# A change to a kernel

A Trainium2 kernel in raw Bass. Each change is traced through the code before it is run; then its result is given, and at the end why.

## The kernel

This version passes the check below. Parts that the changes do not touch are left out, as marked.

~~~python
from contextlib import ExitStack
import concourse.bass as bass
import numpy as np
from concourse import mybir
F32, R32, BF16 = mybir.dt.float32, mybir.dt.float32r, mybir.dt.bfloat16
ALU = mybir.AluOpType
ACT = mybir.ActivationFunctionType
AX = mybir.AxisListType
P = 128
IMAGES, SIDE, D = 8, 16, 256
SEQ = SIDE * SIDE
TOKENS = IMAGES * SEQ
TILES = TOKENS // P
KD = D // P
HEADS, DH = 16, 16
BLOCK = 512
# ... lines 17 to 21 left out
ROW = D + 4
TOP, PACK4 = 4, 2 * P
PAIRS = [(0, 0), (1, 0), (2, 0), (0, 1), (1, 1), (0, 2)]
STACK = len(PAIRS) * DH
SHIFT = 2
RING = 3
class Phase:
    def __init__(self, nc, name):
        self.nc, self.name, self.ctx, self.sems = nc, name, ExitStack(), []
    def sem(self, name):
        s = self.ctx.enter_context(self.nc.semaphore(f"{self.name}_{name}"))
        self.sems.append(s)
        return s
    def sbuf(self, name, shape, dt=F32):
        return self.ctx.enter_context(self.nc.sbuf_tensor(f"{self.name}_{name}", shape, dt))
# ... lines 37 to 48 left out
        self.eng, self.sem, self.n = eng, sem, 0
# ... lines 50 to 56 left out
        last = eng.matmul(out, lhs(a, k), rhs(b, k), start=i == 0, stop=i == len(terms) - 1)
# ... lines 58 to 60 left out
        last = eng.matmul(out, lhs(k), rhs(k), start=k == 0, stop=k == n_k - 1)
# ... lines 62 to 68 left out
def normalise(nc, G, name, norm, loads=(), splits=(), rests=True, stats_there=False, eps=1e-5):
    X, U, RT, ident, ps = G["X"], G["U"], G["RT"], G["ident"], G["psum"]
# ... lines 71 to 178 left out
        self.kind, self.phase = kind, Phase(nc, name)
        sb, sem = self.phase.sbuf, self.phase.sem
# ... lines 181 to 195 left out
def project(nc, G, name, jobs, scr_v=None, stacks=None):
    RT, QF, KF, ps = G["RT"], G["QF"], G["KF"], G["psum"]
    with Phase(nc, name) as ph:
# ... lines 199 to 224 left out
        with nc.Block() as block:
            @block.sync
            def _(sp):
                for n in range(STEPS):
                    _, _, vt, scr_q, scr_k, block = part_of(n)
                    tokens = slice(block * BLOCK, (block + 1) * BLOCK)
# ... lines 231 to 252 left out
            def _(pe):
                for n in range(STEPS):
                    W = part_of(n)[0]["raw"]
# ... lines 256 to 274 left out
            def _(act):
                for n in range(STEPS):
                    W = part_of(n)[0]
# ... lines 278 to 329 left out
def attend(nc, G, name, kind, vt, scr_q, scr_k, wo, bo=None, stacks=None, scr_v=None, scr_r=None, by_columns=False, stats=False):
    X, U, ident, ps, masks = G["X"], G["U"], G["ident"], G["psum"], G["mask"]
    softmax, rel, rows = kind != "linear", kind == "rel", kind == "rows"
    K = STACK + SHIFT if softmax else STACK
    PR = 8
    UNITS = 16
# ... lines 336 to 339 left out
    with Phase(nc, name) as ph:
        QS = ph.sbuf("q_stack", [P, RING, HEADS, SEQ], BF16) if rows else stacks.q
# ... lines 342 to 358 left out
        S = {n: ph.sem(n) for n in names}
# ... lines 360 to 382 left out
        with nc.Block() as block:
            @block.sync
            def _(sp):
# ... lines 386 to 402 left out
                def place_max(b, half):
# ... lines 404 to 406 left out
                    for part in range(2):
                        row = QS[STACK + part:STACK + part + 1, b % RING, half * 8:half * 8 + 8, :]
# ... lines 409 to 623 left out
            def _(dve):
# ... lines 625 to 635 left out
                def maxima(b, u):
                    dve.wait_ge(S["s_done"], index(b, UNITS, u + 1))
                    dve.tensor_reduce(MX[:, u // 8, :, u % 8], s_bank(u), AX.X, ALU.max).then_inc(S["s_used"], 1)
                def split_max(b, half, first=False):
# ... lines 640 to 643 left out
                    dve.tensor_scalar(MR[:, half, 0, :], bank, -1.0, None, ALU.mult).then_inc(S["neg_hi"], 1)
# ... lines 645 to 647 left out
                def mask(b, u):
                    dve.wait_ge(S["st_done"], index(b, TURNS, u // 2 + 1))
                    dve.tensor_tensor(PB[:, u % PR:u % PR + 2, :, 0:P], st_bank(u),
                                      masks[:].unsqueeze(1).to_broadcast([P, 2, 2, P]), ALU.mult).then_inc(S["probs"], 1)
                def normalise_context(b, t):
# ... lines 653 to 655 left out
                    if softmax:
                        dve.reciprocal(IV[:, t, :], src[:, :, DH]).then_inc(S["inv_ready"], 1)
                        dve.wait_ge(S["inv_ready"], index(b, 2, t + 1))
                        dve.tensor_tensor(dst, src[:, :, 0:DH], IV[:, t, :].unsqueeze(2).to_broadcast([P, HEADS, DH]),
                                          ALU.mult).then_inc(S["cn_ready"], 1)
                    else:
                        dve.tensor_copy(dst, src[:, :, 0:DH]).then_inc(S["cn_ready"], 1)
                def add_out(b):
                    dve.wait_ge(S["out_done"], b + 2)
                    dst = (U if rows else X)[:, bass.ds(2 * b, 2), :]
                    dve.tensor_tensor(dst, ps[:, 6, :].rearrange("p (t n) -> p t n", t=2), dst,
                                      ALU.add).then_inc(S["x_ready"], 1)
                    if stats:
                        dve.wait_ge(S["x_ready"], b + 2)
                        for t in range(2):
                            row = G["stats"][:, bass.ds(2 * b + t, 1), :].rearrange("p o n -> p (o n)")
                            src = (U if rows else X)[:, bass.ds(2 * b + t, 1), :].rearrange("p o n -> p (o n)")
                            dve.bn_stats(row, src).then_inc(S["stats"], 1)
# ... lines 674 to 748 left out
def attend_linear(nc, G, name, vt, scr_q, scr_k, wo, by_columns=False):
    X, ps, masks = G["X"], G["psum"], G["mask"]
    RING = 3
    PAIRS_OF = HEADS // 2
    HALF = HEADS // 2
    with Phase(nc, name) as ph:
        QS = ph.sbuf("q_stack", [P, RING, HEADS, SEQ], BF16)
# ... lines 756 to 763 left out
        S = {n: ph.sem(n) for n in names}
# ... lines 765 to 774 left out
        with nc.Block() as block:
# ... lines 776 to 786 left out
            def _(pe):
                def scores(b, p):
# ... lines 789 to 794 left out
                    for u in range(2):
                        for t in range(2):
                            tokens = slice(t * P, (t + 1) * P)
# ... lines 798 to 848 left out
            def _(dve):
                def add_out(b):
                    dve.wait_ge(S["out_done"], b + 1)
                    dst = X[:, 2 * b:2 * b + 2, :]
                    dve.tensor_tensor(dst, ps[:, 6, :].rearrange("p (t n) -> p t n", t=2), dst, ALU.add).then_inc(S["x_ready"], 1)
                for b in range(IMAGES):
                    for p in range(PAIRS_OF):
# ... lines 856 to 858 left out
                        dve.tensor_tensor(PB[:, 2 * p:2 * p + 2], st_bank(p),
                                          masks[:].unsqueeze(1).to_broadcast([P, 2, 2, P]), ALU.mult).then_inc(S["masked"], 1)
# ... lines 861 to 878 left out
def relative(nc, G, name, rel_h, rel_w, scr_r):
    QF, ps = G["QF"], G["psum"]
    with Phase(nc, name) as ph:
# ... lines 882 to 887 left out
        zeroed, done, ready = ph.sem("zeroed"), ph.sem("done"), ph.sem("ready")
# ... lines 889 to 891 left out
        UNITS = [(axis, t) for axis in range(2) for t in range(KD)]
        HALVES = 2 * len(UNITS)
# ... lines 894 to 903 left out
        with nc.Block() as block:
            @block.sync
            def _(sp):
                sp.wait_ge(zeroed, 2)
                for axis, table in enumerate((rel_h, rel_w)):
                    for j in range(8):
                        rows = slice(j * DH, (j + 1) * DH)
                        sp.dma_start(T[rows, axis, :, rows], table).then_inc(placed[axis], 16)
# ... lines 912 to 916 left out
                for s in spilled:
                    sp.wait_ge(s, 16 * HALVES // SLOTS)
            @block.tensor
            def _(pe):
                for u, (axis, t) in enumerate(UNITS):
                    pe.wait_ge(placed[axis], 16 * 8)
                    for g in range(4):
# ... lines 924 to 929 left out
                        last.then_inc(done, 1)
            @block.scalar
            def _(act):
                for u, (axis, t) in enumerate(UNITS):
                    if u >= 2:
                        act.wait_ge(rest1, 2 * (u - 1))
                    for g in range(4):
                        act.wait_ge(done, 4 * u + g + 1)
# ... lines 938 to 966 left out
def route(nc, G, name, wg, bias, n_exp, top, first_col, softmax, scr_g=None, packs=None, pack=PACK, halves=True):
    RT, GW, ident, ps = G["RT"], G["GW"], G["ident"], G["psum"]
    with Phase(nc, name) as ph:
# ... lines 970 to 979 left out
        loaded, done, ready, turned, chain, shifted, exped = (
            ph.sem(s) for s in ("loaded", "done", "ready", "turned", "chain", "shifted", "exped"))
# ... lines 982 to 984 left out
        masked, counted = ph.sem("masked"), ph.sem("counted")
# ... lines 986 to 996 left out
        GT = ph.sbuf("gates_t", [cols, TOKENS]) if scr_g is not None else None
        full = [P, TILES, n_exp, n_exp]
        with nc.Block() as block:
            @block.sync
            def _(sp):
# ... lines 1002 to 1004 left out
                if scr_g is not None:
                    sp.wait_ge(gates_ready, BLOCKS)
                    sp.dma_start(scr_g, GT[:]).then_inc(spilled, 16)
                    sp.wait_ge(spilled, 16)
            @block.tensor
            def _(pe):
                pe.wait_ge(loaded, 16 * (1 + (bias is not None)))
                for n in range(BLOCKS):
# ... lines 1013 to 1015 left out
                    last.then_inc(done, 1)
# ... lines 1017 to 1021 left out
                if packs:
# ... lines 1023 to 1028 left out
                    pe.matmul(ps[:, 6, 0:n], G["ones"][:], mask, start=True, stop=True).then_inc(counted, 1)
# ... lines 1030 to 1037 left out
            def _(act):
                for n in range(BLOCKS):
                    act.wait_ge(done, n + 1)
# ... lines 1041 to 1044 left out
                if scr_g is not None:
                    for n in range(BLOCKS):
                        act.wait_ge(gates_turned, n + 1)
                        act.activation(GT[:, n * BLOCK:(n + 1) * BLOCK], ps[0:cols, n, :], ACT.Copy).then_inc(gates_ready, 1)
            @block.vector
            def _(dve):
# ... lines 1051 to 1070 left out
                if packs:
                    link(dve.tensor_copy(MB[:], MK[:]))
                    dve.sem_inc(masked, 1)
                    dve.wait_ge(counted, 1)
# ... lines 1075 to 1114 left out
                    link(dve.tensor_reduce(G["gate_of_rank"][:, k, :], PK[:], AX.X, ALU.add))
# ... lines 1116 to 1119 left out
def shared(nc, G, name, w, n_exp, n_h, n_rest, rest, scr_g, scr_x, packs):
    X, U, RT, GW, ps = G["X"], G["U"], G["RT"], G["GW"], G["psum"]
# ... lines 1122 to 1129 left out
    UX = G["x_rows"]
# ... lines 1131 to 1134 left out
    def tiles(e):
# ... lines 1136 to 1140 left out
    with Phase(nc, name) as ph:
# ... lines 1142 to 1146 left out
        S = {n: ph.sem(n) for n in names}
        numbered, scattered = ph.sem("numbered"), ph.sem("scattered")
        ids = ph.sbuf("ids", [P, TILES], mybir.dt.int32)
# ... lines 1150 to 1155 left out
        with nc.Block() as block:
            @block.sync
            def _(sp):
                sp.dma_start(WR[:], w[n_exp]).then_inc(S["loaded"], 16)
                per_tile = P // rest
                for e in range(n_exp):
                    m, j = divmod(e, per_tile)
                    end = P if j == per_tile - 1 or e == n_exp - 1 else (j + 1) * rest
                    row = scr_g[e:e + 1, :].rearrange("o n -> (o n)").partition_broadcast(end - j * rest)
                    sp.dma_start(gates_of(m)[j * rest:end], row).then_inc(S["gates_loaded"], 16)
                sp.wait_ge(scattered, 16 * TOP * TILES)
            @block.tensor
            def _(pe):
# ... lines 1169 to 1175 left out
                def use_hidden(e, r, n, m):
                    s = slot(e, n, m)
                    pe.wait_ge(S["g_lo"], tile(e, n, m) + 1)
                    for t in range(TT):
                        if m == 0:
                            pe.wait_ge(S["added"], (e * BLOCKS + n) * TT + t + 1)
                        for i, (a, b) in enumerate(((0, 0), (0, 1), (1, 0))):
                            last = pe.matmul(ps[:, 4 + t, 0:D], GS[:, a, s, t * P:(t + 1) * P], down(r, b, m),
                                             start=m == 0 and i == 0, stop=m == tiles(e) - 1 and i == 2)
                        last.then_inc(S["used"], 1)
                def steps(e, r, n, before):
                    for m in range(tiles(e)):
# ... lines 1188 to 1190 left out
                        elif before:
                            use_hidden(*before, tiles(before[0]) - LAG + m)
# ... lines 1193 to 1201 left out
                for m in range(tiles(last_expert) - LAG, tiles(last_expert)):
                    use_hidden(last_expert, last_expert % 2, BLOCKS - 1, m)
            @block.scalar
            def _(act):
                def steps(e, r, n, splits):
                    for m in range(tiles(e)):
# ... lines 1208 to 1211 left out
                        if m == LAG - 1 and splits:
                            if not (isinstance(e, int) and e == 0):
                                act.wait_ge(S["used"], e * (BLOCKS * n_h * TT))
                            act.wait_ge(S["loaded"], e * 16 + 16)
                            q = slice(n * PART, (n + 1) * PART)
# ... lines 1217 to 1223 left out
            def _(dve):
                dve.sem_inc(S["hidden"], 2)
                dve.sem_inc(S["added"], TT)
                def add_out(e, n):
                    column = 0 if n_rest and is_last(e) else e
                    for t in range(TT):
                        dve.wait_ge(S["used"], (tile(e, n, tiles(e) - 1)) * TT + t + 1)
                        x, gate = X[:, n * TT + t, :], GW[:, n * TT + t, bass.ds(column, 1)]
                        dve.scalar_tensor_tensor(x, ps[:, 4 + t, 0:D], gate, x, ALU.mult, ALU.add).then_inc(S["added"], 1)
                def steps(e, n, before):
                    first = before is None
                    for m in range(tiles(e)):
                        c, s = tile(e, n, m), slot(e, n, m)
                        dve.wait_ge(S["silu"], c + 1)
                        if not first or m >= 2:
                            dve.wait_ge(S["g_lo"], c - 1)
                        if n_rest and is_last(e):
# ... lines 1241 to 1243 left out
                            dve.tensor_tensor(silu, silu, gates_of(m)[:, n * BLOCK:(n + 1) * BLOCK],
                                              ALU.mult).then_inc(S["gated"], 1)
                            dve.wait_ge(S["gated"], n * n_rest + m + 1)
                        dve.tensor_tensor(GF[:, s], ps[:, 2 * s + 1, :], SL[:, s], ALU.mult).then_inc(S["hidden"], 1)
                        if not first or m >= 2:
                            dve.wait_ge(S["used"], (c - 1) * TT)
# ... lines 1250 to 1254 left out
                    steps(e, 0, None if isinstance(e, int) and e == 0 else (e - 1, BLOCKS - 1))
                    for n in range(1, BLOCKS):
                        steps(e, n, (e, n - 1))
                expert(0, 0)
                expert(1, 1)
# ... lines 1260 to 1277 stand in the diff
                def steps(e, r, n, splits):
                    for m in range(tiles(e)):
                        s = slot(e, n, m)
                        pool.wait_ge(S["g_hi"], tile(e, n, m) + 1)
                        pool.tensor_tensor(GS[:, 1, s], GF[:, s], GS[:, 0, s], ALU.subtract).then_inc(S["g_lo"], 1)
                        if m == LAG - 1 and splits:
                            pool.wait_ge(S["w_hi"], e * PARTS + n + 1)
                            q = slice(n * PART, (n + 1) * PART)
                            pool.tensor_tensor(WS[:, 1 - r, 1, q], WR[:, q], WS[:, 1 - r, 0, q],
                                               ALU.subtract).then_inc(S["w_split"], 1)
                        scatter(2 * tile(e, n, m))
                        scatter(2 * tile(e, n, m) + 1)
# ... lines 1290 to 1292 left out
                expert(0, 0)
                expert(1, 1)
def streamed(nc, G, name, w, n_h, packs, scr_x, scr_y, out):
    X, ident, ps = G["X"], G["ident"], G["psum"]
    UP = 2 * KD * P
# ... lines 1298 to 1304 stand in the diff
        SU = ph.sbuf("up_split", [P, 2, 2, WU], R32)
        SD = ph.sbuf("down_split", [P, 2, 2, WD], R32)
        XT = ph.sbuf("x_pack", [P, RINGX, HALVES, ROW])
        XS = ph.sbuf("x_split", [P, 2, 2, KD, PACK4], R32)
        SL = ph.sbuf("silu", [P, 2, PACK4])
        hidden = ps[:, 3, 0:PACK4]
# ... lines 1311 to 1323 stand in the diff
            return SU[:, r, a, o:o + P]
        def down(r, a, m):
            return SD[:, r, a, m * D:(m + 1) * D]
        def tile_of(weights, m):
            return weights.rearrange("p (w m n) -> p w m n", w=2 * KD, m=n_h)[:, :, m, :]
# ... lines 1329 to 1332 left out
        with nc.Block() as block:
            @block.sync
            def _(sp):
                def load_weights(i):
                    r = i % 2
                    e = sp.value_load(G["pack_expert"][0:1, i:i + 1], min_val=0, max_val=w.shape[0] - 1)
                    row = w[bass.ds(e, 1)].rearrange("o p n -> (o p) n")
                    if i >= 2:
                        sp.wait_ge(S["up_lo"], (i - 1) * n_h)
                    sp.dma_start(RU[:, r], row[:, 0:WU]).then_inc(up_loaded[r], 16)
                    if i >= 2:
                        sp.wait_ge(S["down_lo"], (i - 1) * n_h)
                    sp.dma_start(RD[:, r], row[:, WU:WU + WD]).then_inc(down_loaded[r], 16)
# ... lines 1346 to 1352 stand in the diff
                load_weights(0)
# ... lines 1354 to 1381 stand in the diff
                    pe.wait_ge(x_loaded[i % RINGX], 16 * (i // RINGX + 1))
                    if i:
                        pe.wait_ge(S["x_lo"], i)
                    for j in range(HALVES):
                        for k in range(KD):
                            last = pe.transpose(turned()[:, k, j * P:(j + 1) * P],
                                                XT[:, i % RINGX, j, k * P:(k + 1) * P], ident[:])
# ... lines 1389 to 1400 left out
                def use_hidden(i, m):
                    c = i * n_h + m
                    pe.wait_ge(S["g_lo"], c + 1)
                    pe.wait_ge(S["down_lo"], c + 1)
                    if m == 0 and i >= 2:
                        pe.wait_ge(S["y_ready"], i - 1)
                    for t in range(HALVES):
# ... lines 1408 to 1410 left out
                    last.then_inc(S["used"], 1)
                turn_x(0)
                for i in range(packs):
                    for m in range(n_h):
# ... lines 1415 to 1418 left out
                        if c >= 0:
                            use_hidden(*divmod(c, n_h))
                for c in range(packs * n_h - LAG, packs * n_h):
                    use_hidden(*divmod(c, n_h))
            @block.scalar
            def _(act):
# ... lines 1425 to 1436 left out
                def high_down(i, m):
                    r, q = i % 2, slice(m * D, (m + 1) * D)
                    if m == 0:
                        act.wait_ge(down_loaded[r], 16 * (i // 2 + 1))
                    if i >= 2:
                        act.wait_ge(S["used"], (i - 2) * n_h + m + 1)
# ... lines 1443 to 1446 left out
                for i in range(packs):
                    for m in range(n_h):
# ... lines 1449 to 1457 left out
                        if c >= 2:
                            act.wait_ge(S["used"], c - 1)
# ... lines 1460 to 1463 left out
            def _(dve):
# ... lines 1465 to 1467 left out
                def low_down(i, m):
                    r, q = i % 2, slice(m * D, (m + 1) * D)
                    dve.wait_ge(S["down_hi"], i * n_h + m + 1)
                    dve.tensor_tensor(SD[:, r, 1, q], RD[:, r, q], SD[:, r, 0, q], ALU.subtract).then_inc(S["down_lo"], 1)
                def take_out(i):
# ... lines 1473 to 1480 stand in the diff
                        c = i * n_h + m
                        dve.wait_ge(S["silu"], c + 1)
                        if c:
                            dve.wait_ge(S["g_lo"], c)
                        dve.tensor_tensor(hidden, ps[:, c % 2, PACK4:2 * PACK4], SL[:, c % 2], ALU.mult).then_inc(S["hidden"], 1)
                        low_down(i, m)
                        if m == 2 and i + 1 < packs:
                            low_x(i + 1)
                        dve.wait_ge(S["g_hi"], c + 1)
                        dve.tensor_tensor(GS[:, 1, c % 2], hidden, GS[:, 0, c % 2], ALU.subtract).then_inc(S["g_lo"], 1)
# ... lines 1491 to 1504 stand in the diff
                    r = i % 2
                    pool.wait_ge(S["up_hi"], i * n_h + m + 1)
# ... lines 1507 to 1520 stand in the diff
                take_ids(1)
                for i in range(packs):
                    for m in range(n_h):
                        if i + 1 < packs:
                            low_up(i + 1, m)
                        if i and m >= n_h - HALVES:
                            scatter(i - 1, m - n_h + HALVES)
                        if m == 1 and i + 2 < packs:
                            take_ids(i + 2)
                for j in range(HALVES):
                    scatter(packs - 1, j)
def routed(nc, G, name, hidden, packs, scr_x, scr_y, stats=False):
    X, U, UX, W, ident, ps = G["X"], G["U"], G["x_rows"], G["w_all"], G["ident"], G["psum"]
    n_h = hidden // P
    UP = 2 * KD * hidden
    TURN, TAKE = 1, 2
    with Phase(nc, name) as ph:
        RINGX, AHEAD = 8, 5
        XT = ph.sbuf("x_pack", [P, RINGX, ROW])
# ... lines 1540 to 1543 left out
        Y = ph.sbuf("y_pack", [P, 3, D])
        ID = ph.sbuf("token_of_slot", [P, packs, 1], mybir.dt.uint32)
        scattered = [ph.sem(f"scattered{i}") for i in range(TILES)]
        x_loaded, y_stored = [ph.sem(f"x_loaded{r}") for r in range(RINGX)], [ph.sem(f"y_stored{r}") for r in range(3)]
        back = [ph.sem(f"back{i}") for i in range(4)]
        names = ["x_turned", "x_ready", "up_done", "silu", "hidden", "h_turned", "h_ready", "down_done", "y_ready", "id_ready",
                 "added", "stats"]
        S = {n: ph.sem(n) for n in names}
# ... lines 1552 to 1559 left out
        with nc.Block() as block:
            @block.sync
            def _(sp):
                def load_x(i):
                    if i >= RINGX:
                        sp.wait_ge(S["x_turned"], i - RINGX + 1)
                        sp.wait_ge(S["id_ready"], i - RINGX + 1)
                    sp.dma_start(XT[:, i % RINGX], scr_x[i * PACK:(i + 1) * PACK, :]).then_inc(x_loaded[i % RINGX], 16)
                for done in scattered:
                    sp.wait_ge(done, 16)
                for i in range(packs):
                    load_x(i)
                for r in range(3):
                    sp.wait_ge(y_stored[r], 16 * ((packs + 2 - r) // 3))
                for c in range(4):
                    tokens = slice(c * BLOCK, (c + 1) * BLOCK)
                    sp.dma_start(U[:, 4 * c:4 * c + 4, :], scr_y[tokens, :].rearrange("(t p) d -> p t d", p=P)).then_inc(back[c], 16)
            @block.tensor
            def _(pe):
# ... lines 1579 to 1582 left out
                def turn_x(i):
                    pe.wait_ge(x_loaded[i % RINGX], 16 * (i // RINGX + 1))
                    if i >= 2:
                        pe.wait_ge(S["x_ready"], i - 1)
                    for k in range(KD):
                        last = pe.transpose(x_bank(i)[:, k, :], XT[:, i % RINGX, k * P:(k + 1) * P], ident[:])
# ... lines 1589 to 1602 left out
                def use_hidden(i):
                    pe.wait_ge(S["h_ready"], i + 1)
                    if i >= 2:
                        pe.wait_ge(S["y_ready"], i - 1)
# ... lines 1607 to 1642 left out
            def _(dve):
                for i in range(packs + TAKE):
                    if i < packs:
# ... lines 1646 to 1648 left out
                        dve.tensor_tensor(GF[:, i % 2], up_bank(i)[:, 1, :], SL[:, i % 2], ALU.mult).then_inc(S["hidden"], 1)
                    if i >= TAKE:
                        j = i - TAKE
                        dve.wait_ge(S["down_done"], j + 1)
                        if j >= 3:
                            dve.wait_ge(y_stored[j % 3], 16 * (j // 3))
                        dve.tensor_copy(Y[:, j % 3], out_bank(j)).then_inc(S["y_ready"], 1)
                for t in range(TILES):
                    dve.wait_ge(back[t // 4], 16)
                    dve.tensor_tensor(X[:, t, :], X[:, t, :], U[:, t, :], ALU.add).then_inc(S["added"], 1)
                    if stats:
                        dve.wait_ge(S["added"], t + 1)
                        dve.bn_stats(G["stats"][:, t, :], X[:, t, :]).then_inc(S["stats"], 1)
            @block.gpsimd
            def _(pool):
                pool.wait_ge(G["emptied"], 16)
                for t in range(TILES):
                    slot = bass.IndirectOffsetOnAxis(ap=G["slots"][:, 0, t:t + 1], axis=0)
                    pool.indirect_dma_start(scr_x, slot, UX[:, t, :], None, bounds_check=packs * PACK - 1,
                                            oob_is_err=False).then_inc(scattered[t], 16)
                def take_ids(i):
                    pool.wait_ge(x_loaded[i % RINGX], 16 * (i // RINGX + 1))
                    pool.tensor_copy(ID[:, i], XT[:, i % RINGX, D:D + 1]).then_inc(S["id_ready"], 1)
                for i in range(AHEAD):
                    take_ids(i)
                for i in range(packs):
                    if i + AHEAD < packs:
                        take_ids(i + AHEAD)
                    pool.wait_ge(S["id_ready"], i + 1)
                    pool.wait_ge(S["y_ready"], i + 1)
                    token = bass.IndirectOffsetOnAxis(ap=ID[:, i, :], axis=0)
                    pool.indirect_dma_start(scr_y, token, Y[:, i % 3, :], None, bounds_check=TOKENS - 1,
                                            oob_is_err=False).then_inc(y_stored[i % 3], 16)
def program(nc, A, out):
    scr = {n: nc.dram_tensor(f"scr_{n}", [3, D, TOKENS], BF16, kind="Internal").ap() for n in ("q0", "k0", "q1", "k1")}
    scr["r"] = nc.dram_tensor("scr_r", [6, D, TOKENS], BF16, kind="Internal").ap()
    scr["g"] = nc.dram_tensor("scr_g", [9, TOKENS], F32, kind="Internal").ap()
    packs2 = TOKENS // PACK + ROUTED - 1
# ... lines 1687 to 1693 stand in the diff
        def sb(name, shape, dt=F32):
            return ctx.enter_context(nc.sbuf_tensor(name, shape, dt))
        G = {"X": sb("x_tokens", [P, TILES, D]), "U": sb("u_tokens", [P, TILES, D]), "ident": sb("ident", [P, P]),
             "group_avg": sb("group_avg", [P, P]), "mask": sb("mask", [P, 2, P]),
             "stats": sb("stats", [P, TILES, 6]), "where": sb("where", [STACK, SEQ], BF16), "before": sb("before", [P, 8, 8]),
             "lower": sb("lower", [P, P], BF16), "ones": sb("ones", [P, P], BF16), "count": sb("count", [P, packs4]), "empty": sb("empty_row", [P, ROW])}
        G["psum"] = ctx.enter_context(nc.psum_tensor("psum", [P, 8, 512], F32))
        X = G["X"]
        with Phase(nc, "load") as ph:
# ... lines 1703 to 1708 stand in the diff
                def _(sp):
                    sp.dma_start(X[:], A["x"].rearrange("b (t y) x c -> (y x) (b t) c", t=2)).then_inc(loaded, 16)
                    sp.dma_start(G["ident"][:], A["c_ident"]).then_inc(loaded, 16)
                    sp.dma_start(G["group_avg"][:], A["c_group"]).then_inc(loaded, 16)
                    sp.dma_start(G["mask"][:], A["c_mask"]).then_inc(loaded, 16)
                    for i in range(len(PAIRS)):
                        sp.dma_start(where32[i:i + len(PAIRS) * (DH - 1) + 1:len(PAIRS), :],
                                     A["c_where"][i * DH:(i + 1) * DH, :]).then_inc(loaded, 16)
                    sp.dma_start(G["before"][:], A["c_before"]).then_inc(loaded, 16)
                @block.gpsimd
# ... lines 1719 to 1730 stand in the diff
                    dve.tensor_copy(G["where"][:], where32[:]).then_inc(cast, 1)
        fill = ctx.enter_context(Phase(nc, "fill"))
        filled = fill.sem("filled")
        vs = ExitStack()
        def values_tensor(name):
            vs.close()
            G["v0"] = vs.enter_context(nc.sbuf_tensor(name, [P, TILES, D], F32)) if name else None
        def attention_inputs(queries=None):
# ... lines 1739 to 1741 left out
            for n in ("RT", "KF") if queries is not None else ("RT", "QF", "KF"):
                G[n] = part.enter_context(nc.sbuf_tensor(f"{n}_{nc.next_id()}", [P, KD, TOKENS], F32))
            return part
        def projection(part, name, wqkv, bias=None):
            def sb(n, shape, dt=F32):
                return part.enter_context(nc.sbuf_tensor(f"{name}_{n}", shape, dt))
# ... lines 1748 to 1758 left out
        with attention_inputs() as part:
# ... lines 1760 to 1762 left out
            project(nc, G, "p0", [(W0, True, G["v0"], scr["q0"], scr["k0"]), (W1, False, G["U"], scr["q1"], scr["k1"])])
        attend_linear(nc, G, "a0", G["v0"], scr["q0"], scr["k0"], A["L0_conv_w_out0"], by_columns=True)
        attend_linear(nc, G, "a1", G["U"], scr["q1"], scr["k1"], A["L0_conv_w_out1"])
        stacks = Stacks(nc, G, "s2", "rel")
        with attention_inputs(G["U"]) as part:
# ... lines 1768 to 1770 left out
            project(nc, G, "p2", [(W, False, G["v0"], scr["q0"], scr["k0"])], stacks=stacks)
            relative(nc, G, "r2", A["rel_h"], A["rel_w"], scr["r"])
        attend(nc, G, "a2", "rel", G["v0"], scr["q0"], scr["k0"], A["L1_conv_proj_w"], A["L1_conv_proj_b"], stacks, scr_r=scr["r"],
               stats=True)
        stacks.phase.__exit__(None, None, None)
        stacks = Stacks(nc, G, "s3", "rows")
        with attention_inputs() as part:
# ... lines 1778 to 1780 left out
            project(nc, G, "p3", [(W, False, G["v0"], scr["q0"], scr["k0"])], scr["v"], stacks)
        attend(nc, G, "a3", "rows", G["v0"], scr["q0"], scr["k0"], A["L2_attn_wo"], A["L2_attn_bo"], stacks, scr_v=scr["v"])
        stacks.phase.__exit__(None, None, None)
        values_tensor(None)
        with ExitStack() as part:
            G["GW"] = part.enter_context(nc.sbuf_tensor("gates4", [P, TILES, ROUTED], F32))
            G["slots"] = part.enter_context(nc.sbuf_tensor("slots4", [P, 1, TILES], mybir.dt.uint32))
            G["pack_expert"] = part.enter_context(nc.sbuf_tensor("pack_expert4", [P, packs2], mybir.dt.int32))
            UX = G["x_rows"] = part.enter_context(nc.sbuf_tensor("x_rows4", [P, TILES, ROW], F32))
            W = G["w_all"] = part.enter_context(nc.sbuf_tensor("w_all4", [P, ROUTED, A["w_ffn2"].shape[2]], F32))
            outer = part.enter_context(Phase(nc, "w4"))
            G["w_loaded"], G["emptied"] = outer.sem("w_loaded"), outer.sem("emptied")
            empty = scr["x2"].rearrange("(a p) d -> p a d", p=P)
            ahead = [(empty, G["empty"][:].unsqueeze(1).to_broadcast([P, packs2, ROW]), G["emptied"])]
            ahead += [(W[:, e, :], A["w_ffn2"][e], G["w_loaded"]) for e in range(ROUTED)]
            ahead += [(scr["x4"].rearrange("(a p) d -> p a d", p=P),
                       G["empty"][:].unsqueeze(1).to_broadcast([P, packs4 * PACK4 // P, ROW]), filled)]
            affine_norm(nc, G, "f3", A["L2_attn_gamma"], A["L2_attn_beta"], ahead, UX)
            with nc.sbuf_tensor("x_norm4", [P, KD, TOKENS], F32) as RT:
                G["RT"] = RT
                rows = dict(G, U=UX[:, :, 0:D])
                normalise(nc, rows, "n4", "layer")
                route(nc, G, "g4", A["L2_ffn_Wg"], None, ROUTED, 1, 0, False, packs=packs2, halves=False)
            routed(nc, G, "e4", FFN2_HIDDEN, packs2, scr["x2"], scr["y2"], stats=True)
# ... lines 1805 to 1814 left out
        with ExitStack() as part:
            def sb(name, shape, dt=F32):
                return part.enter_context(nc.sbuf_tensor(name, shape, dt))
# ... lines 1818 to 1822 left out
            G["gate_of_rank"] = sb("gate_of_rank6", [P, TOP, TILES])
            G["pack_expert"] = sb("pack_expert6", [P, packs4], mybir.dt.int32)
            UX = G["x_rows"] = sb("x_rows6", [P, TILES, ROW])
# ... lines 1826 to 1835 left out
def affine_norm(nc, G, name, gamma, beta, ahead, rows, eps=1e-5):
    X, U = G["X"], G["U"]
    with Phase(nc, name) as ph:
        GB = ph.sbuf("gamma_beta", [P, 2, D])
        ids = ph.sbuf("ids", [P, TILES], mybir.dt.int32)
        numbered = ph.sem("numbered")
# ... lines 1842 to 1846 left out
        with nc.Block() as block:
# ... lines 1848 to 1858 left out
            def _(dve):
# ... lines 1860 to 1869 left out
                for t in range(TILES):
                    dve.scalar_tensor_tensor(U[:, t, :], U[:, t, :], MV[:, t, 0:1], GB[:, 0, :], ALU.subtract,
                                             ALU.mult).then_inc(scaled, 1)
                dve.wait_ge(std_ready, 1)
                inverse_root(dve, link, SD[:], VE[:], RS[:], TM[:])
                for t in range(TILES):
                    dve.wait_ge(scaled, t + 1)
                    dve.wait_ge(with_beta, t + 1)
                    dve.scalar_tensor_tensor(X[:, t, :], U[:, t, :], RS[:, t:t + 1], X[:, t, :], ALU.mult,
                                             ALU.add).then_inc(chain, 1)
            @block.gpsimd
            def _(pool):
                pool.iota(ids[:], [[P, TILES]], base=0, channel_multiplier=1).then_inc(numbered, 1)
                pool.memset(rows[:, :, D + 1:ROW], 0.0).then_inc(numbered, 1)
                pool.wait_ge(numbered, 2)
                pool.tensor_copy(rows[:, :, D], ids[:]).then_inc(numbered, 1)
                pool.wait_ge(loaded, 32)
                for t in range(TILES):
                    pool.tensor_tensor(X[:, t, :], X[:, t, :], GB[:, 1, :], ALU.add).then_inc(with_beta, 1)
# ... lines 1889 to 1897 left out
    same = (i[:, None] // SIDE == i[None, :] // SIDE).astype(np.float32) / SIDE
# ... lines 1899 to 1913 left out
    n_h, rest = divmod(hidden, P)
# ... lines 1915 to 1937 left out
~~~

## The check

Each version is built for the chip and then run in the instruction-level simulator with its race detector on. The run must end, and the outputs must be finite and agree with the reference within bounds. A version can fail by a data race, a semaphore race, a deadlock, NaN or inf, wrong values, a read of memory that it has not written, or a refusal by the build. The simulator fills memory that was never written with NaN and refuses most reads of bytes that still belong to an earlier tile.

## Change 1, to the kernel above

~~~diff
--- before.py
+++ after.py
@@ -1260,18 +1260,18 @@
                 add_out(last_expert, BLOCKS - 1)
             @block.gpsimd
             def _(pool):
-                pool.iota(ids[:], [[TOP * P, TILES]], base=0, channel_multiplier=TOP).then_inc(numbered, 1)
-                pool.memset(UX[:, :, D + 1:ROW], 0.0).then_inc(numbered, 1)
+                pool.iota(ids[:], [[P, TILES]], base=0, channel_multiplier=1).then_inc(numbered, 1)
+                pool.memset(UX[:, :, D + 2:ROW], 0.0).then_inc(numbered, 1)
                 pool.wait_ge(numbered, 2)
                 pool.tensor_copy(UX[:, :, D], ids[:]).then_inc(numbered, 1)
-                pool.wait_ge(numbered, 3)
                 pool.wait_ge(G["emptied"], 16)
                 def scatter(i):
                     k, t = divmod(i, TILES)
-                    if k and t == 0:
-                        pool.wait_ge(scattered, 16 * i)
-                        pool.tensor_scalar(UX[:, :, D], UX[:, :, D], 1.0, None, ALU.add).then_inc(numbered, 1)
-                        pool.wait_ge(numbered, 3 + k)
+                    if t == 0:
+                        if k:
+                            pool.wait_ge(scattered, 16 * i)
+                        pool.tensor_copy(UX[:, :, D + 1], G["gate_of_rank"][:, k, :]).then_inc(numbered, 1)
+                        pool.wait_ge(numbered, 4 + k)
                     slot = bass.IndirectOffsetOnAxis(ap=G["slots"][:, k, t:t + 1], axis=0)
                     pool.indirect_dma_start(scr_x, slot, UX[:, t, :], None, bounds_check=packs * PACK4 - 1,
                                             oob_is_err=False).then_inc(scattered, 16)
@@ -1298,7 +1298,6 @@
     WU, WD = n_h * UP, n_h * D
     LAG, RINGX = 2, 4
     HALVES = PACK4 // P
-    CHUNK = 2
     with Phase(nc, name) as ph:
         RU = ph.sbuf("up_raw", [P, 2, WU])
         RD = ph.sbuf("down_raw", [P, 2, WD])
@@ -1311,13 +1310,12 @@
         GS = ph.sbuf("hidden_split", [P, 2, 2, PACK4], R32)
         Y = ph.sbuf("y_pack", [P, 2, HALVES, D])
         ID = ph.sbuf("row_of_slot", [P, packs, HALVES, 1], mybir.dt.uint32)
-        YB = ph.sbuf("y_back", [P, 4, CHUNK, TOP, D])
+        GT = ph.sbuf("gate_of_slot", [P, packs, HALVES])
         up_loaded, down_loaded = ([ph.sem(f"{n}{r}") for r in range(2)] for n in ("up_loaded", "down_loaded"))
         y_stored = [ph.sem(f"y_stored{r}") for r in range(2)]
         x_loaded = [ph.sem(f"x_loaded{r}") for r in range(RINGX)]
-        back = [ph.sem(f"back{r}") for r in range(4)]
         names = ["x_turned", "x_hi", "x_lo", "up_hi", "up_lo", "down_hi", "down_lo", "up_done", "silu", "hidden", "g_hi",
-                 "g_lo", "used", "y_ready", "id_ready", "added", "stored"]
+                 "g_lo", "used", "y_ready", "id_ready", "seeded", "stored"]
         S = {n: ph.sem(n) for n in names}
         def up(r, a, k, m, which):
             o = which * (WU // 2) + k * n_h * P + m * P
@@ -1346,7 +1344,7 @@
                 def load_x(i):
                     if i >= RINGX:
                         sp.wait_ge(S["x_turned"], i - RINGX + 1)
-                        sp.wait_ge(S["id_ready"], HALVES * (i - RINGX + 1))
+                        sp.wait_ge(S["id_ready"], 2 * (i - RINGX + 1))
                     src = scr_x[i * PACK4:(i + 1) * PACK4, :].rearrange("(j p) d -> p j d", p=P)
                     sp.dma_start(XT[:, i % RINGX], src).then_inc(x_loaded[i % RINGX], 16)
                 load_x(0)
@@ -1354,28 +1352,18 @@
                 load_x(1)
                 load_weights(1)
                 load_x(2)
+                sp.dma_start(scr_y[0:TOKENS, :].rearrange("(t p) d -> p t d", p=P), X[:]).then_inc(S["seeded"], 16)
+                sp.dma_start(scr_y[TOKENS:TOKENS + P, :], G["empty"][:, 0:D]).then_inc(S["seeded"], 16)
                 for i in range(2, packs):
                     if i + 1 < packs:
                         load_x(i + 1)
                     load_weights(i)
                 for r in range(2):
                     sp.wait_ge(y_stored[r], 16 * HALVES * ((packs + 1 - r) // 2))
-                tokens = scr_y.rearrange("(t p k) d -> p t k d", p=P, k=TOP)
-                rows = out.rearrange("b (t y) x c -> (y x) (b t) c", t=2)
-                for c in range(TILES // CHUNK):
-                    tiles = slice(c * CHUNK, (c + 1) * CHUNK)
-                    if c >= 4:
-                        sp.wait_ge(S["added"], (c - 3) * CHUNK * TOP)
-                    sp.dma_start(YB[:, c % 4], tokens[:, tiles]).then_inc(back[c % 4], 16)
-                    if c >= 3:
-                        done = slice((c - 3) * CHUNK, (c - 2) * CHUNK)
-                        sp.wait_ge(S["added"], (c - 2) * CHUNK * TOP)
-                        sp.dma_start(rows[:, done], X[:, done, :]).then_inc(S["stored"], 16)
-                for c in range(TILES // CHUNK - 3, TILES // CHUNK):
-                    done = slice(c * CHUNK, (c + 1) * CHUNK)
-                    sp.wait_ge(S["added"], (c + 1) * CHUNK * TOP)
-                    sp.dma_start(rows[:, done], X[:, done, :]).then_inc(S["stored"], 16)
-                sp.wait_ge(S["stored"], 16 * (TILES // CHUNK))
+                sums = scr_y[0:TOKENS, :].rearrange("(p r) d -> p (r d)", p=P)
+                rows = out.rearrange("b y x c -> (b y x) c").rearrange("(p r) d -> p (r d)", p=P)
+                sp.dma_start(rows, sums).then_inc(S["stored"], 16)
+                sp.wait_ge(S["stored"], 16)
             @block.tensor
             def _(pe):
                 def turn_x(i):
@@ -1473,8 +1461,10 @@
                     dve.wait_ge(S["used"], (i + 1) * n_h)
                     if i >= 2:
                         dve.wait_ge(y_stored[i % 2], 16 * HALVES * (i // 2))
+                    dve.wait_ge(S["id_ready"], 2 * (i + 1))
                     banks = ps[:, 4 + 2 * (i % 2):6 + 2 * (i % 2), 0:D]
-                    dve.tensor_copy(Y[:, i % 2], banks).then_inc(S["y_ready"], 1)
+                    dve.tensor_tensor(Y[:, i % 2], banks, GT[:, i].unsqueeze(2).to_broadcast([P, HALVES, D]),
+                                      ALU.mult).then_inc(S["y_ready"], 1)
                 low_x(0)
                 for i in range(packs):
                     for m in range(n_h):
@@ -1491,14 +1481,6 @@
                         if m == LAG and i:
                             take_out(i - 1)
                 take_out(packs - 1)
-                for t in range(TILES):
-                    c, j = divmod(t, CHUNK)
-                    dve.wait_ge(back[c % 4], 16 * (c // 4 + 1))
-                    for k in range(TOP):
-                        if k:
-                            dve.wait_ge(S["added"], t * TOP + k)
-                        dve.scalar_tensor_tensor(X[:, t, :], YB[:, c % 4, j, k, :], G["gate_of_rank"][:, k, t:t + 1], X[:, t, :],
-                                                 ALU.mult, ALU.add).then_inc(S["added"], 1)
             @block.gpsimd
             def _(pool):
                 def low_up(i, m):
@@ -1507,14 +1489,19 @@
                     pool.tensor_tensor(tile_of(SU[:, r, 1], m), tile_of(RU[:, r], m), tile_of(SU[:, r, 0], m), ALU.subtract).then_inc(S["up_lo"], 1)
                 def take_ids(i):
                     pool.wait_ge(x_loaded[i % RINGX], 16 * (i // RINGX + 1))
-                    for j in range(HALVES):
-                        pool.tensor_copy(ID[:, i, j], XT[:, i % RINGX, j, D:D + 1]).then_inc(S["id_ready"], 1)
+                    pool.tensor_copy(ID[:, i, :, 0], XT[:, i % RINGX, :, D]).then_inc(S["id_ready"], 1)
+                    pool.tensor_copy(GT[:, i, :], XT[:, i % RINGX, :, D + 1]).then_inc(S["id_ready"], 1)
                 def scatter(i, j):
-                    pool.wait_ge(S["id_ready"], i * HALVES + j + 1)
+                    pool.wait_ge(S["id_ready"], 2 * (i + 1))
                     pool.wait_ge(S["y_ready"], i + 1)
+                    if j == 0:
+                        if i:
+                            pool.wait_ge(y_stored[(i - 1) % 2], 16 * HALVES * ((i - 1) // 2 + 1))
+                        else:
+                            pool.wait_ge(S["seeded"], 32)
                     row = bass.IndirectOffsetOnAxis(ap=ID[:, i, j, :], axis=0)
-                    pool.indirect_dma_start(scr_y, row, Y[:, i % 2, j, :], None, bounds_check=TOP * TOKENS - 1,
-                                            oob_is_err=False).then_inc(y_stored[i % 2], 16)
+                    pool.indirect_dma_start(scr_y, row, Y[:, i % 2, j, :], None, bounds_check=TOKENS + P - 1,
+                                            compute_op=ALU.add).then_inc(y_stored[i % 2], 16)
                 for m in range(n_h):
                     low_up(0, m)
                 take_ids(0)
@@ -1687,7 +1674,7 @@
     scr["x2"] = nc.dram_tensor("scr_x2", [packs2 * PACK, ROW], F32, kind="Internal").ap()
     packs4 = TOP * TOKENS // PACK4 + ROUTED - 1
     scr["x4"] = nc.dram_tensor("scr_x4", [packs4 * PACK4, ROW], F32, kind="Internal").ap()
-    scr["y4"] = nc.dram_tensor("scr_y4", [TOP * TOKENS, D], F32, kind="Internal").ap()
+    scr["y4"] = nc.dram_tensor("scr_y4", [TOKENS + P, D], F32, kind="Internal").ap()
     scr["y2"] = nc.dram_tensor("scr_y2", [TOKENS, D], F32, kind="Internal").ap()
     scr["v"] = nc.dram_tensor("scr_v", [TOKENS, D], F32, kind="Internal").ap()
     with ExitStack() as ctx:
@@ -1703,6 +1690,7 @@
             where32 = ph.sbuf("where32", [STACK, SEQ])
             steps = ph.sbuf("steps", [P, P], mybir.dt.int32)
             counts = ph.sbuf("counts", [P, packs4], mybir.dt.int32)
+            spare = ph.sbuf("spare", [P, 1], mybir.dt.int32)
             loaded, cast, counted = ph.sem("loaded"), ph.sem("cast"), ph.sem("counted")
             with nc.Block() as block:
                 @block.sync
@@ -1719,12 +1707,14 @@
                 def _(pool):
                     pool.iota(steps[:], [[1, P]], base=0, channel_multiplier=-1).then_inc(counted, 1)
                     pool.iota(counts[:], [[1, packs4]], base=0, channel_multiplier=0).then_inc(counted, 1)
+                    pool.iota(spare[:], [[1, 1]], base=TOKENS, channel_multiplier=1).then_inc(counted, 1)
                 @block.vector
                 def _(dve):
                     dve.memset(G["ones"][:], 1.0).then_inc(cast, 1)
                     dve.memset(G["empty"][:, 0:D], 0.0).then_inc(cast, 1)
-                    dve.memset(G["empty"][:, D:ROW], 2.0 * TOP * TOKENS).then_inc(cast, 1)
-                    dve.wait_ge(counted, 2)
+                    dve.memset(G["empty"][:, D + 1:ROW], 0.0).then_inc(cast, 1)
+                    dve.wait_ge(counted, 3)
+                    dve.tensor_copy(G["empty"][:, D:D + 1], spare[:]).then_inc(cast, 1)
                     dve.tensor_scalar(G["lower"][:], steps[:], 0.5, None, ALU.is_gt).then_inc(cast, 1)
                     dve.tensor_copy(G["count"][:], counts[:]).then_inc(cast, 1)
                     dve.wait_ge(loaded, 16 * (5 + len(PAIRS)))
~~~

### Trace

1. Hunks in order.
- `shared`, pool: `ids` becomes the token number; the memset starts at column `D + 2`; `pool.wait_ge(numbered, 3)` is removed; at `t == 0` a copy of `gate_of_rank[:, k, :]` goes into `UX[:, :, D + 1]`, then `wait_ge(numbered, 4 + k)`.
- `streamed`: `CHUNK`, `YB`, `back`, `added` go; `GT` [P, packs, HALVES] and `seeded` are new.
- `load_x`: the `id_ready` count is written with the literal 2.
- sp: two seed DMAs into `scr_y` on `seeded`; the read-back loop becomes one DRAM-to-DRAM DMA to `out`.
- `take_out`: waits `id_ready`, multiplies the PSUM banks by `GT`; the final dve sum is removed.
- pool: `take_ids` copies ids and gates; `scatter` accumulates with `compute_op=ALU.add`, `oob_is_err=False` is dropped, new waits at `j == 0`.
- `program`: `scr_y4` is [TOKENS + P, D]; `spare` iota; column D of `empty` holds `TOKENS + p`, columns D+1.. hold 0.

2. Constants: TOKENS 2048, TILES 16, HALVES 2, TOP 4, ROW 260, RINGX 4. ROUTED is not printed; `G["before"]` has shape [P, 8, 8].

3. `numbered` in `shared`. Iota and memset give 2, the id copy 3, the gate copy of k = 0 gives 4, and `4 + k` is 4; k = 1 gives 5, k = 3 gives 7. Does the removed wait for 3 leave the first scatter ahead of the id copy? The value 4 needs all four increments, so column D is written by then. Columns D, D+1 and D+2..259 are disjoint among the three writers.

4. Overwriting column D+1 for k = 1. The sixteen scatters of k = 0 read `UX[:, t, :]`. `pool.wait_ge(scattered, 16 * i)` at i = 16 asks for 256, the full count of all DMAs issued so far; the same at i = 32 and 48. `G["gate_of_rank"]` is written in `route`, an earlier phase, and was already read later by the passing code. The reads are covered.

5. The `empty` row. `counted` reaches 3 only with all three iotas, and `dve.wait_ge(counted, 3)` precedes the copy of `spare`. Empty slots carry id 2048 + p. In `routed`, `bounds_check=TOKENS - 1` with `oob_is_err=False` still drops them, since 2048 > 2047. In `streamed` the largest id is 2175, equal to `TOKENS + P - 1`, so no index is out of bounds. `scr["x4"].rearrange("(a p) d -> p a d", p=P)` and `"(j p) d -> p j d"` keep slot row mod 128 equal to the partition, so spare ids are unique within one DMA. What follows the `cast` increments at the phase end is left out.

6. `id_ready`. `take_ids` increments twice per pack, in pack order: 0, 1, then i + 2 at m == 1. `load_x(4)` waits for 2, both copies of pack 0 out of slot 0. `take_out(0)` waits 2 before reading `GT[:, 0]`; `take_out(packs - 1)` waits `2 * packs`, the total. All consumers wait at even values, where both copies of a pack are counted. Whether a value of 2 could be met by a copy of pack 1 ahead of one of pack 0 rests on pool completion order; the Trainium skill ("GPSIMD Engine Reference") has every core take instructions in turn and completion need all eight, which gives in-order increments.

7. `take_out` operands. One input is PSUM (`banks`, [P, 2, 256]), the other SBUF broadcast to [P, 2, 256], the output SBUF. One PSUM input on the vector engine is legal. Empty slots get gate 0.0 times a finite result of zero rows, so 0.

8. Seeding. Both DMAs increment `seeded`; `scatter(0, 0)` waits for 32, the full count of both. `scatter(0, 1)` is issued by the same sequencer after that wait. `X` is last written in `shared`, an earlier phase, and no longer written in `streamed`. All 2176 rows are written before the first accumulate reads them. Accumulation is issued from `pool`, the only queue on which it is permitted.

9. Pack against pack. `scatter(1, 0)` waits `y_stored[0] >= 16 * 2 * 1 = 32`, both halves of pack 0. `scatter(2, 0)` waits `y_stored[1] >= 32`; `scatter(3, 0)` waits `y_stored[0] >= 64`, packs 0 and 2. At each wait no later DMA on that semaphore has been issued, so the count is full. Consecutive packs never overlap, and no cycle arises: the wait is on DMAs the pool has already issued.

10. Half against half within a pack. The new waits sit under `if j == 0:`. `scatter(i, 1)` waits only on `id_ready` and `y_ready`, so its DMA is issued while that of `scatter(i, 0)` may be in flight. Both are read-modify-writes into `scr_y`. Do they touch the same rows? Real tokens: a pack has one expert (`pack_expert[0:1, i]`), and a token appears once per expert, so those rows differ. Empty slots: slot (j, p) carries id `TOKENS + p` whatever j is. If partition p is empty in both halves, both DMAs accumulate onto row 2048 + p.

11. Does that case occur? `packs4 = 8192 / 256 + ROUTED - 1` gives `(ROUTED - 1) * 256` empty slots in all. With ROUTED = 8 that is 1792 empty slots among at most 8 partly filled packs plus wholly unused ones. If every expert's last pack held at least 128 tokens and no pack were unused, at most 8 × 128 = 1024 slots would be empty. So some pack has more than 128 empty slots, and then some p is empty in both halves. The bound holds for any ROUTED above 2. In the passing code these ids were 16384, beyond the bound, and were dropped; they are now live writes. The Trainium skill ("DMA: Bandwidth & Descriptors") states that two DMAs on one queue are not ordered, and that an accumulating DMA beside another access to the same bytes needs a wait on the earlier DMA's semaphore. No printed line puts such a wait between j = 0 and j = 1. The added values are zero, so the numbers are unharmed, but the two accesses are unordered.

12. Final store. sp waits `y_stored[r] >= 32 * ((packs + 1 - r) // 2)`, all scatters of each parity, and then copies rows 0..2047. Row `t * 128 + p` of the seed matches `ids` (base p, step P). The load layout maps tile `(b t)`, partition `(y x)` to flat token b·256 + t·128 + p, the order of `(b y x)`. Both sides are [128, 4096] fp32, and `stored` is waited to 16. SBUF use shrinks with `YB` gone.

13. Weighing. Counts, bounds, shapes and values close; no deadlock or unwritten read shows. What remains is step 11: two accumulating scatters of one pack hitting the same spare rows of `scr_y` with nothing between them, present on any routing by the slot count. The forecast is a data race in DRAM, met at the first pack with a partition empty in both halves.

Verdict before the run: it fails with a data race (chance of passing: 35 in 100).

### Result

The version failed with a data race.

~~~text
RaceCondition: Single-core race (core 0)
READ(scr_y4) without proper synchronization with prior op WRITE(scr_y4) that updates e6_y_stored1 to 80, but this READ only waited on e6_y_stored1 >= 64 since its last clear or decrement (64 increments before that are not counted). Both are SDMA packets (numbered per (queue, engine) ring, over the whole run, in the order their producers registered them): prior is packet #113 on SWDGE queue 0 (qPoolDynamic) engine 8; current is packet #114 on SWDGE queue 0 (qPoolDynamic) engine 8: same ring (engine 8), but no packet from #113 up to (not including) #114 carries DMB, and a bit on the later packet [cut]
Prior Instruction I-26119 :  PL DMACopy out=[dt.float32@scr_y4_set:[[256, 2176], [1, 256]]] in=[dt.float32@e6_y_pack_set+512:[[1024, 128], [1, 256]], dt.uint32@e6_row_of_slot_set+10:[[78, 128], [1, 1]], R[Pool_val_2175_26117]] queue=qPoolDynamic mode=Copy oob_is_err=True cce_op=AluOpType.add single_packet=False ant_dge_precooked=False  update:S[e6_y_stored1]+=16
Current Instruction I-26126 :  PL DMACopy out=[dt.float32@scr_y4_set:[[256, 2176], [1, 256]]] in=[dt.float32@e6_y_pack_set+768:[[1024, 128], [1, 256]], dt.uint32@e6_row_of_slot_set+11:[[78, 128], [1, 1]], R[Pool_val_2175_26124]] queue=qPoolDynamic mode=Copy oob_is_err=True cce_op=AluOpType.add single_packet=False ant_dge_precooked=False  update:S[e6_y_stored1]+=16
~~~

## Trying a fix

Step 10 found this. I-26119 is `scatter(5, 0)` (id offset +10), raising `e6_y_stored1` to 80; I-26126 is `scatter(5, 1)` (+11), whose latest counted wait is 64. The ring text is cut. A `j == 1` wait for the first half's own count is missing.

~~~diff
--- before.py
+++ after.py
@@ -1500,4 +1500,6 @@
                         else:
                             pool.wait_ge(S["seeded"], 32)
+                    else:
+                        pool.wait_ge(y_stored[i % 2], 16 * (HALVES * (i // 2) + j))
                     row = bass.IndirectOffsetOnAxis(ap=ID[:, i, j, :], axis=0)
                     pool.indirect_dma_start(scr_y, row, Y[:, i % 2, j, :], None, bounds_check=TOKENS + P - 1,
~~~

For pack 5 the new wait asks for 16 * (2 * 2 + 1) = 80, exactly the count the message names, and for pack 0 it asks for 16. Only DMAs that `pool` has already issued are awaited, so no cycle arises. Later packs already wait for both halves of the pack before. No memory is added. The remaining risk is a second fault hidden behind the first, most likely in the direct copy to `out`, whose waits look complete. Chance of passing: 88 in 100.

The patched version passed the check.

The run confirms that one wait between the two halves of a pack clears the race; it does not show which rows met, and the patched version was not run on a chip. The patch gives up the overlap of the two halves' DMAs and holds the pool's later instructions meanwhile. Separate spare rows for each half would be another place to mend, not tried.

## Why change 1 failed

The rule comes from the Trainium skill ("DMA: Bandwidth & Descriptors"): an accumulating DMA must wait for the semaphore of an earlier access to the same bytes, because one ring does not order a later read after an earlier write. Before the change the empty slots carried 16384, beyond `bounds_check`, and `oob_is_err=False` dropped them. On a chip an addition to a shared row could be lost, but if only spare rows are shared, they receive zeros and the final copy reads only `scr_y[0:TOKENS, :]` (not run).

On a chip. If only spare rows are shared, only the checker objects to this; by the code and the pages no harm to the result on a chip then follows (not run).

The trace in hindsight. Steps 10 and 11 decided it, and they hold: the waits under `if j == 0:` leave the two halves unordered on shared spare rows. ROUTED = 8 was a guess from the shape of `before`; the stride 78 in the message is 39 packs × 2, hence 8. Step 10's disjointness of real tokens rested on the left-out slot code in `route`. The trace names no reason for leaving 35 in 100 to a pass; the result shows that the detector does check two indirect DMAs against each other.

To carry over. When a DMA accumulates, list every other DMA that can access the same bytes, the other half of the same pack included. Padding slots count too once their ids change from dropped out-of-bounds ids to live spare rows. Check that the later DMA of each pair is issued only after the earlier one's full semaphore count.
